# A change to a kernel

A Trainium2 kernel in raw Bass. Each change is traced through the code before it is run; then its result is given, and at the end why.

## The inputs

From the reference program:

~~~python
kernel_name = 'mk_prb_d2_jaxref_r8_2739e7'
~~~

The reference program's inputs, by name, type and shape:

~~~text
L0_attn_hidden_states: float32 [4, 512, 256]
L0_attn_w_qkv: float32 [768, 256]
L0_attn_b_qkv: float32 [768]
L0_attn_w_out: float32 [256, 256]
L0_attn_b_out: float32 [256]
L0_ffn_gate_weight: float32 [16, 256]
L0_ffn_w_gate: float32 [16, 256, 176]
L0_ffn_w_up: float32 [16, 256, 176]
L0_ffn_w_down: float32 [16, 176, 256]
L0_ffn_ws_gate: float32 [256, 352]
L0_ffn_ws_up: float32 [256, 352]
L0_ffn_ws_down: float32 [352, 256]
L1_attn_w_qkv: float32 [384, 256]
L1_attn_b_qkv: float32 [384]
L1_attn_w_out: float32 [256, 256]
L1_attn_b_out: float32 [256]
L1_ffn_W1: float32 [7, 256, 256]
L1_ffn_Wg: float32 [7, 256, 256]
L1_ffn_W2: float32 [7, 256, 256]
L1_ffn_Ws1: float32 [256, 256]
L1_ffn_Wsg: float32 [256, 256]
L1_ffn_Ws2: float32 [256, 256]
L1_ffn_gate_w: float32 [256, 7]
L1_ffn_gate_b: float32 [7]
L1_ffn_biases: float32 [7]
~~~

## The kernel

This version passes the check below. Parts that the changes do not touch are left out, as marked.

~~~python
import concourse.bass as bass
from concourse import mybir
from contextlib import ExitStack
P = 128
B, S, H = 4, 512, 256
T = B * S
TT = T // P
KH = H // P
QT = S // P
# ... lines 10 to 16 stand in the diff
NG, R, HD = 8, 4, 8
EPS = 1e-5
LN_COLS = 2 * (E0 + 1)
LN_COLS1 = 2 * (E1 + 1)
AW0 = KH * 3 * H + KH * H + KH * E0
AW1 = KH * (H + 2 * NG * HD) + KH * H + KH * (E1 + 1)
# ... lines 23 to 64 stand in the diff
        def carve(tensor):
            at = [0]
# ... lines 67 to 85 left out
        (w0_hi, w0_lo), _ = attention_weights(AW0, 3 * H, E0)
# ... lines 87 to 90 left out
        tr, tf = carve(work_r), carve(work_f)
# ... lines 92 to 98 left out
        tr, tf = carve(work_r), carve(work_f)
# ... lines 100 to 107 left out
        pt = [tf(R, S) for _ in range(2)]
        ot = tf(S)
# ... lines 110 to 128 stand in the diff
        s_dve, s_xb, s_ve, s_rt = sem("s_dve"), sem("s_xb"), sem("s_ve"), sem("s_rt")
        s_xn, s_xnT, s_xh, s_xl = sem("s_xn"), sem("s_xnT"), sem("s_xh"), sem("s_xl")
        s_lg, s_ex, s_exd = sem("s_lg"), sem("s_ex"), sem("s_exd")
        s_gw, s_gt, s_wt = sem("s_gw"), sem("s_gt"), sem("s_wt")
        s_lc, s_g0, s_g1 = sem("s_lc"), sem("s_g0"), sem("s_g1")
        a_pj, a_hi, a_lo, a_vt, a_vx = sem("a_pj"), sem("a_hi"), sem("a_lo"), sem("a_vt"), sem("a_vx")
        a_vh, a_vl, a_sc, a_m, a_n = sem("a_vh"), sem("a_vl"), sem("a_sc"), sem("a_m"), sem("a_n")
        a_e, a_r, a_p, a_pt, a_ph, a_pl = (sem(n) for n in ("a_e", "a_r", "a_p", "a_pt", "a_ph", "a_pl"))
        a_cx, a_ch, a_cl, a_o, a_y = (sem(n) for n in ("a_cx", "a_ch", "a_cl", "a_o", "a_y"))
# ... lines 138 to 143 stand in the diff
        b_km = sem("b_km")
        b_pv, b_ot, b_ox, b_rc, b_on, b_nt = (sem(n) for n in ("b_pv", "b_ot", "b_ox", "b_rc", "b_on", "b_nt"))
        b_nh, b_nl, b_o, b_y = (sem(n) for n in ("b_nh", "b_nl", "b_o", "b_y"))
        block = ctx.enter_context(nc.Block())
# ... lines 148 to 156 stand in the diff
            if s == NG + 1:
                return {"maxima": 1, "values": 4, "stack_k": 6, "stack_q": 9, "outputs": 14, "project": QT * R}
# ... lines 159 to 162 left out
        def _(sp):
            for b in range(B):
                sp.dma_start(x[:, b * QT:(b + 1) * QT, :],
                             x_in[b * S:(b + 1) * S, :].rearrange("(t p) h -> p t h", p=P)).then_inc(s_x[b], 16)
# ... lines 167 to 183 stand in the diff
        @block.gpsimd
        def _(pool):
            nc.gpsimd.memset(zero[:, 0:1], 0.0).then_inc(s_zero, 1)
            nc.gpsimd.memset(zero[:, 1:2], -0.5).then_inc(s_zero, 1)
            pool.wait_ge(s_zero, 2)
            def high(o, i):
                return nc.gpsimd.tensor_tensor(o, i, zero[:, 0:1].broadcast_to([P, i.shape[1]]), ALU.add)
# ... lines 191 to 196 left out
            def add_bias(layer):
                pool.wait_ge(s_xn, (layer + 1) * TT)
                nc.gpsimd.tensor_tensor(x[:], x[:], bo[layer].unsqueeze(1).broadcast_to([P, TT, H]),
                                        ALU.add).then_inc(s_xb, 1)
            def split_tile(layer, f, wh):
                fw_hi, fw_lo = fw[layer]
                high(fw_hi[:, f, :], raw[:, f * WS:(f + 1) * WS]).then_inc(s_wh, 1)
                pool.wait_ge(s_wh, wh)
                nc.gpsimd.tensor_tensor(fw_lo[:, f, :], raw[:, f * WS:f * WS + WT],
                                        fw_hi[:, f, 0:WT].bitcast(f32), ALU.subtract).then_inc(s_split, 1)
# ... lines 207 to 227 left out
            def key_copies(b, g):
                pool.wait_ge(b_ks, b * NG + (g + 1))
                for r in range(R):
# ... lines 231 to 255 stand in the diff
                nc.tensor.matmul(o, w_hi, x_hi, start=first, stop=False)
                nc.tensor.matmul(o, w_hi, x_lo, start=False, stop=False)
                return nc.tensor.matmul(o, w_lo, x_hi, start=False, stop=last)
            def tokens_t(layer, b):
                pe.wait_ge(s_xn, layer * TT + (b + 1) * QT)
# ... lines 261 to 265 left out
            def logits(layer, b, o):
                gate_hi, gate_lo = (w0_hi[2], w0_lo[2]) if layer == 0 else (w1_hi[2], w1_lo[2])
                tok = slice(b * S, (b + 1) * S)
# ... lines 269 to 278 left out
            def to_tokens(bank, y_hi, y_lo, w_hi, w_lo, first, last):
                for t in range(QT):
                    tok = slice(t * P, (t + 1) * P)
                    ins = mm3(psum[:, bank + t // 2, (t % 2) * H:(t % 2 + 1) * H], y_hi[:, tok], y_lo[:, tok],
                              w_hi, w_lo, first and t % 2 == 0, last and t % 2 == 1)
                return ins
            def gating_transposes(layer, cols):
                pe.wait_ge(s_gw, B + layer)
                for t in range(TT):
                    ins = nc.tensor.transpose(psum[:, 4 - layer + t // 4, (t % 4) * P:(t % 4 + 1) * P],
                                              gw[:, t * cols:t * cols + P].bitcast(f32), ident)
                ins.then_inc(s_gt, 1)
# ... lines 291 to 459 left out
            def stage(b, s, last):
# ... lines 461 to 463 left out
                for i in range(QT * R):
# ... lines 465 to 504 left out
                        stack_q(s + 1)
# ... lines 506 to 512 stand in the diff
                        logits(1, n, psum[:, 4 + n, :])
                if not front:
                    values(b, s - 1, QT - 2)
                    values(b, s - 1, QT - 1)
            def sequence(b, last):
# ... lines 518 to 524 stand in the diff
            tokens_t(1, 2)
            pe.wait_ge(s_split, SPLIT_A1)
# ... lines 527 to 539 left out
            pe.wait_ge(b_qs, 1)
            stage(0, 0, False)
# ... lines 542 to 554 stand in the diff
                                                  on[:, b * QT + t, k * P:(k + 1) * P], ident)
                    ins.then_inc(b_nt, 1)
            for b in range(B):
                tok = slice(b * S, (b + 1) * S)
                pe.wait_ge(b_nl, 2 * b + 2)
                for i in range(KH):
# ... lines 561 to 568 stand in the diff
                return nc.scalar.copy(o, i)
            def high_parts(layer, b):
                for k in range(KH):
                    act.wait_ge(s_xnT, layer * 2 * B + b * KH + k + 1)
                    copy(xt_hi[:, k, b * S:(b + 1) * S], psum[:, xt_bank(layer, b, k), :]).then_inc(s_xh, 1)
            def normalised(layer, b):
                act.wait_ge(s_nm, layer * B + b + 1)
                for t in range(b * QT, (b + 1) * QT):
                    nc.scalar.activation(xn[:, t, :], x[:, t, :], ACT.Identity, scale=rs[:, 4, t:t + 1],
                                         bias=rs[:, 7, t:t + 1]).then_inc(s_xn, 1)
# ... lines 579 to 581 left out
            def gating_exp(ne, count, n):
                act.wait_ge(s_ex, count)
                nc.scalar.activation(pr[:, 0:n, 0:ne], pr[:, 0:n, 0:ne], ACT.Exp).then_inc(s_exd, 1)
            def gating_weights(layer):
                act.wait_ge(s_gt, layer + 1)
                copy(wt[:, :].rearrange("p (a b) -> p a b", a=B), psum[:, 4 - layer:8 - layer, :]).then_inc(s_wt, 1)
# ... lines 588 to 665 left out
            def outputs(b, g):
# ... lines 667 to 669 left out
                copy(ot[:], psum[:, 7, :]).then_inc(b_ot, 1)
            def stage(b, s, last):
                back, stacks = s >= 1, not (last and s >= NG - 1)
# ... lines 673 to 681 stand in the diff
                            act.wait_ge(b_st, b * (2 * NG * QT) + ((g * QT + t) * 2 + h + 1))
                            if g * QT + t >= 2:
                                act.wait_ge(b_pv, b * (NG * QT) + (g * QT + t - 1))
                            nc.scalar.activation(pt[t % 2][:, 2 * h:2 * h + 2, :], psum[:, 3 + 2 * h:5 + 2 * h, :],
                                                 ACT.Exp, scale=float(HD) ** -0.5).then_inc(b_ex, 1)
# ... lines 687 to 715 left out
            logits(1, 1, psum[:, 5, :])
            stack_q(0, 1)
# ... lines 718 to 734 stand in the diff
            done = [0]
            def then(ins):
                done[0] += 1
                ins.then_inc(s_dve, 1)
                dve.wait_ge(s_dve, done[0])
# ... lines 740 to 748 left out
            def root(layer, b):
# ... lines 750 to 756 left out
                v.scalar_tensor_tensor(out=rs[:, 7, tiles], in0=mv[:, tiles, 0], scalar=-1.0, in1=rstd,
                                       op0=ALU.mult, op1=ALU.mult).then_inc(s_nm, 1)
            def low_parts(layer, b):
                for k in range(KH):
                    dve.wait_ge(s_xh, layer * 2 * B + b * KH + k + 1)
                    tok = slice(b * S, (b + 1) * S)
# ... lines 763 to 772 stand in the diff
                    v.tensor_copy(lg[:, :, 0:ne], logits).then_inc(s_lc, 1)
                else:
                    v.tensor_tensor(lg[:, :, 0:ne], logits, gate_b.unsqueeze(1).broadcast_to([P, TT, ne]),
                                    ALU.add).then_inc(s_lc, 1)
                dve.wait_ge(s_lc, layer + 1)
            def gating(layer, ne, top, count, tiles, n, chain, base):
                step = [0]
                assert layer == 1 or n == QT
                def then(ins):
                    step[0] += 1
                    ins.then_inc(chain, 1)
                    dve.wait_ge(chain, base + step[0])
# ... lines 785 to 790 left out
                def exponents():
                    if layer == 0:
                        then(v.tensor_copy(l, lg[:, tiles, 0:ne]))
                    then(v.reduce_max(sm5, l, AX.X))
                    v.tensor_tensor(p, l, col(sm5), ALU.subtract).then_inc(s_ex, 1)
# ... lines 796 to 824 left out
            def add_to_tokens(tiles, bank):
                return v.tensor_tensor(x[:, tiles, :], x[:, tiles, :],
                                       psum[:, bank:bank + 2, :].rearrange("p c (t h) -> p (c t) h", h=H), ALU.add)
# ... lines 828 to 939 left out
            def normalise(b, g):
# ... lines 941 to 944 left out
                v.tensor_tensor(on[:, bass.ts(b, QT), g * 32:(g + 1) * 32].rearrange("p t (r d) -> p t r d", d=HD),
                                o[:, :, 0:HD].rearrange("p (t r) d -> p t r d", r=R),
                                rec[:].rearrange("p (t r) -> p t r", r=R).unsqueeze(3).broadcast_to([P, QT, R, HD]),
# ... lines 948 to 965 stand in the diff
                    if s == NG + 1 and i == turn["values"] + 1:
# ... lines 967 to 987 left out
            v.memset(rec[:], 0.0).then_inc(b_on, 1)
# ... lines 989 to 998 stand in the diff
                stage(B - 1, s, True)
            normalise(B - 1, NG - 1)
            for n in range(2 * B):
                dve.wait_ge(b_nh, n + 1)
                b, k = n // KH, n % KH
                v.tensor_tensor(on_lo[:, k, b * S:(b + 1) * S], psum[:, n, :], on_hi[:, k, b * S:(b + 1) * S].bitcast(f32),
                                ALU.subtract).then_inc(b_nl, 1)
            dve.wait_ge(s_xb, 2)
# ... lines 1007 to 1013 stand in the diff
    from concourse.bass_utils import run_bass_kernel_spmd
    a = {k: np.ascontiguousarray(v) for k, v in inputs.items()}
    zeros = lambda *s: np.zeros(s, np.float32)
    def halves(w):
        return w.reshape(KH, P, -1).transpose(1, 0, 2).reshape(P, -1)
# ... lines 1019 to 1024 left out
    def ffn(gate, up, down, groups, nf, hidden_expert, experts):
        tiles = groups * nf
# ... lines 1027 to 1038 left out
    def wide(w):
        return w.transpose(1, 0, 2).reshape(H, -1)
    pad = G0 * NF0 * P - E0 * F0 - FS0
    ffn0 = ffn(np.concatenate([wide(a["L0_ffn_w_gate"]), a["L0_ffn_ws_gate"], zeros(H, pad)], 1),
# ... lines 1043 to 1052 stand in the diff
            for slot, part in enumerate((0, 0, 1)):
# ... lines 1054 to 1057 left out
                    selk[g * HD + d, part, g, 32 * r + slot * HD + d] = 1.0
    sel = np.concatenate([selq.reshape(P, -1), selk.reshape(P, -1)], 1)
    const = zeros(P, CF)
    const[:, 0:P] = np.eye(P, dtype=np.float32)
# ... lines 1062 to 1067 stand in the diff
        const[:, P + 1 + E0 * E0 + e * E1:P + 1 + E0 * E0 + e * E1 + e] = 1.0
    bias = np.concatenate([columns(a["L0_attn_b_qkv"]), columns(a["L1_attn_b_qkv"]),
                           np.broadcast_to(a["L1_ffn_gate_b"], (P, E1)),
                           np.broadcast_to(a["L1_ffn_biases"], (P, E1)),
# ... lines 1072 to 1078 stand in the diff
        arrays[f"in_{name}"] = np.ascontiguousarray(value)
        args.append(nc.dram_tensor(f"in_{name}", value.shape, mybir.dt.float32, kind="ExternalInput").ap())
    args.append(nc.dram_tensor("out_0", (T, H), mybir.dt.float32, kind="ExternalOutput").ap())
# ... lines 1082 to 1084 left out
~~~

## The check

Each version is built for the chip and then run in the instruction-level simulator with its race detector on. The run must end, and the outputs must be finite and agree with the reference within bounds. A version can fail by a data race, a semaphore race, a deadlock, NaN or inf, wrong values, a read of memory that it has not written, or a refusal by the build. The simulator fills memory that was never written with NaN and refuses most reads of bytes that still belong to an earlier tile. The race detector takes semaphore waits and drains, with what follows from them, as order. Queue order serves between TensorE's matmuls and transposes, except in the row-tile case below; on another engine it does not order a compute instruction's write after an earlier compute instruction's read, whatever the distance. It also counts as data races, when nothing orders them, two engines on one PSUM bank and 32-partition quadrant, reads included; two matmuls from different row tiles of one tiling mode into one bank and quadrant; and two Pool instructions in which different Q7 cores both read or both write the same 16 partitions, the cores being counted from each operand's start partition. A wait on an engine's compute instruction covers its earlier compute instructions. Most reads of SBUF or PSUM bytes last written under another tensor's name are refused, padding included.

## Change 1, to the kernel above

~~~diff
--- before.py
+++ after.py
@@ -10,7 +10,11 @@
 E0, TOP0, F0, FS0 = 16, 4, 176, 352
 E1, TOP1, F1 = 7, 3, 256
 NF0, G0 = 5, 5
-NF1, G1 = 4, 4
+NFS1 = F1 // 128
+NB1 = T * TOP1 // P + E1 - 1
+WD = 2 * KH * P + H
+WE1 = KH * 2 * WD
+NCH1 = (E1 + 1) * KH
 WC = 2 * KH * P
 WT = WC + H
 WS = WT + P
@@ -23,42 +27,87 @@
 NSELQ = 2 * 4 * P
 NSELK = 2 * NG * P
 GATE_STEPS = 12
-CF = P + 1 + E0 * E0 + E1 * E1 + R
+CF0 = P + 1 + E0 * E0 + E1 * E1 + R
+NJ = T // P
+CF = CF0 + 2 * P + 16 + 80 + NJ
+SBUF0 = 16512
 BF = 6 + 3 + 2 * E1 + 2 * H
-def program(nc, x_in, aw0_in, aw1_in, sel_in, ffn0_in, ffn1_in, const_in, bias_in, out):
+def program(nc, x_in, aw0_in, aw1_in, sel_in, ffn0_in, moe1_in, const_in, bias_in, out):
     f32, f32r = mybir.dt.float32, mybir.dt.float32r
     ALU, ACT, AX = mybir.AluOpType, mybir.ActivationFunctionType, mybir.AxisListType
     ctx = ExitStack()
     with ctx:
-        def sb(name, shape, dt=f32):
-            return ctx.enter_context(nc.sbuf_tensor(name, shape, dt))
+        i32, u32 = mybir.dt.int32, mybir.dt.uint32
+        def place(name, col, shape, dt=f32):
+            return nc.alloc_sbuf_tensor_at(name, shape, dt, offset=SBUF0 + 4 * col)
         def sem(name):
             return ctx.enter_context(nc.semaphore(name))
-        x = sb("x", [P, TT, H])
-        xn = sb("xn", [P, TT, H])
-        xt_hi = sb("xt_hi", [P, KH, T], f32r)
-        xt_lo = sb("xt_lo", [P, KH, T], f32r)
-        wt = sb("wt", [P, T], f32r)
-        raw = sb("raw", [P, NF0 * WS])
-        awr = sb("awr", [P, max(2 * AW0, 2 * AW1 + NSELQ + NSELK)], f32r)
-        const = sb("const", [P, CF])
-        bias = sb("bias", [P, BF])
-        st = sb("st", [P, TT, 6])
-        mv = sb("mv", [P, TT, 2])
-        zero = sb("zero", [P, 2])
-        rs = sb("rs", [P, 8, TT])
-        lg = sb("lg", [P, TT, E0])
-        pr = sb("pr", [P, TT, E0])
-        rank = sb("rank", [P, TT, E0])
-        gw = sb("gw", [P, TT * LN_COLS + P], f32r)
-        work_r = sb("work_r", [P, 13824], f32r)
-        work_f = sb("work_f", [P, 7760])
+        XT, WT0, RAW, AWR = 4096, 12288, 14336, 18816
+        XN = AWR + 5664
+        WORK = XN + 4096
+        TAIL = WORK + 13824 + 7760
+        x = place("x", 0, [P, TT, H])
+        xt_hi = place("xt_hi", XT, [P, KH, T], f32r)
+        xt_lo = place("xt_lo", XT + 4096, [P, KH, T], f32r)
+        wt = place("wt", WT0, [P, T], f32r)
+        raw = place("raw", RAW, [P, NF0 * WS])
+        awr = place("awr", AWR, [P, 5664], f32r)
+        xn = place("xn", XN, [P, TT, H])
+        work_r = place("work_r", WORK, [P, 13824], f32r)
+        work_f = place("work_f", WORK + 13824, [P, 7760])
+        const = place("const", TAIL, [P, CF])
+        bias = place("bias", TAIL + 808, [P, BF])
+        st = place("st", TAIL + 1344, [P, TT, 6])
+        mv = place("mv", TAIL + 1440, [P, TT, 2])
+        zero = place("zero", TAIL + 1472, [P, 2])
+        rs = place("rs", TAIL + 1480, [P, 8, TT])
+        lg = place("lg", TAIL + 1608, [P, TT, E0])
+        pr = place("pr", TAIL + 1864, [P, TT, E0])
+        rank = place("rank", TAIL + 2120, [P, TT, E0])
+        gw = place("gw", TAIL + 2376, [P, TT * LN_COLS + P], f32r)
+        on = place("on", RAW, [P, TT, H])
+        slot = place("slot", TAIL + 2376, [P, TT * TOP1], i32)
+        wk = place("wk", TAIL + 2424, [P, TT * TOP1])
+        eid = place("eid", TAIL + 2472, [P, 64], i32)
+        r8 = place("r8", WT0, [P, TT, 8])
+        m8 = place("m8", WT0 + 128, [P, TT, 8])
+        i8 = place("i8", WT0 + 256, [P, TT, 8], u32)
+        fi = place("fi", WT0 + 384, [P, TT, TOP1])
+        oh = place("oh", WT0 + 432, [P, TT, TOP1, E1])
+        mask = place("mask", WT0 + 768, [P, TT, E1])
+        tmp = place("tmp", WT0 + 880, [P, TT, TOP1, E1])
+        scan = [place(f"scan{i}", WT0 + 1216 + 184 * i, [P, 25, E1]) for i in range(2)]
+        base = place("base", WT0 + 1584, [P, TT, E1])
+        small = place("small", WT0 + 1696, [P, 64])
+        cmpb = place("cmpb", WT0, [P, NB1 * E1])
+        stage1 = place("stage1", WT0, [P, 2, WD])
+        wexp = place("wexp", XN, [P, E1 * WE1], f32r)
+        wsh = place("wsh", AWR + 2 * AW1, [P, NFS1, 2, WD], f32r)
+        on_hi = place("on_hi", TAIL - 8192, [P, KH, T], f32r)
+        on_lo = place("on_lo", TAIL - 4096, [P, KH, T], f32r)
+        xb = place("xb", RAW, [P, 3, H])
+        xbh = place("xbh", RAW + 768, [P, 2, KH, P], f32r)
+        xbl = place("xbl", RAW + 1280, [P, 2, KH, P], f32r)
+        sgb = place("sgb", RAW + 1792, [P, 2, F1])
+        hb = place("hb", RAW + 2304, [P, 2, F1])
+        hbh = place("hbh", RAW + 2816, [P, 2, KH, P], f32r)
+        hbl = place("hbl", RAW + 3328, [P, 2, KH, P], f32r)
+        yb = place("yb", RAW + 3840, [P, 2, H])
+        yg = place("yg", XN, [P, TT * TOP1, H])
+        h1_hi = place("h1_hi", XN + 4 * WE1, [P, 4, S], f32r)
+        h1_lo = place("h1_lo", XN + 4 * WE1 + 2048, [P, 4, S], f32r)
+        sg1 = place("sg1", XN + 4 * WE1 + 4096, [P, 2, S])
+        hh1 = place("hh1", XN + 4 * WE1 + 5120, [P, 2, S])
         psum = ctx.enter_context(nc.psum_tensor("psum", [P, 8, 512], f32))
         ident = const[:, 0:P]
         kone = const[:, P:P + 1]
         low0 = const[:, P + 1:P + 1 + E0 * E0]
-        low1 = const[:, P + 1 + E0 * E0:CF - R]
-        head_rows = const[:, CF - R:CF]
+        low1 = const[:, P + 1 + E0 * E0:CF0 - R]
+        head_rows = const[:, CF0 - R:CF0]
+        before, ones = const[:, CF0:CF0 + P], const[:, CF0 + P:CF0 + 2 * P]
+        numbers = const[:, CF0 + 2 * P:CF0 + 2 * P + 16]
+        blocks = const[:, CF0 + 2 * P + 16:CF0 + 2 * P + 96]
+        fills = const[:, CF0 + 2 * P + 96:CF]
         bq0, bq1 = bias[:, 0:6], bias[:, 6:9]
         gate_b, route_b = bias[:, 9:9 + E1], bias[:, 9 + E1:9 + 2 * E1]
         bo = [bias[:, BF - (2 - i) * H:BF - (1 - i) * H] for i in range(2)]
@@ -110,19 +159,14 @@
         mx = tf(2, QT * R)
         rec = tf(QT * R)
         ks = tf(S)
-        tr = carve(work_r[:, 13824 - 2 * KH * T:13824])
-        on_hi, on_lo = tr(KH, T), tr(KH, T)
-        on = xn
         tf = carve(work_f)
-        fw = []
-        for nf in (NF0, NF1):
-            tiles = carve(work_r)(nf, WS + WT)
-            fw.append((tiles[:, :, 0:WS], tiles[:, :, WS:WS + WT]))
+        tiles = carve(work_r)(NF0, WS + WT)
+        fw = [(tiles[:, :, 0:WS], tiles[:, :, WS:WS + WT])]
         tr = carve(work_r[:, NF0 * (WS + WT):13824])
         h_hi, h_lo = tr(4, S), tr(4, S)
         sg, su, hh = tf(2, S), tf(2, S), tf(2, S)
         compared = [[work_f[:, a + i * n:a + (i + 1) * n] for i in range(2)]
-                    for a, n in ((KH * S + QT * S + 4 * QT, QT * E0 * E0), (6192, TT * E1 * E1))]
+                    for a, n in ((KH * S + QT * S + 4 * QT, QT * E0 * E0),)]
         s_x, s_c = [sem(f"s_xin{b}") for b in range(B)], sem("s_c")
         s_lt, s_lx, s_zero, s_nm = (sem(n) for n in ("s_lt", "s_lx", "s_zero", "s_nm"))
         s_raw, s_split, s_wh = sem("s_raw"), sem("s_split"), sem("s_wh")
@@ -138,6 +182,15 @@
         f_gu, f_s, f_p, f_h, f_hi, f_lo, f_dn, f_y = (
             [sem(f"{n}{i}") for i in range(2)] for n in ("f_gu", "f_s", "f_p", "f_h", "f_hi", "f_lo", "f_dn", "f_y"))
         s_out = sem("s_out")
+        m_mask, m_pre, m_tot, m_slot = sem("m_mask"), sem("m_pre"), sem("m_tot"), sem("m_slot")
+        m_init, m_scat = sem("m_init"), sem("m_scat")
+        m_raw, m_own, m_whi, m_wlo = [sem(f"m_raw{i}") for i in range(2)], sem("m_own"), sem("m_whi"), sem("m_wlo")
+        m_xb, m_st = [sem(f"m_xb{i}") for i in range(3)], [sem(f"m_st{i}") for i in range(2)]
+        m_tx, m_xh, m_xl, m_u, m_sg, m_h = (sem(n) for n in ("m_tx", "m_xh", "m_xl", "m_u", "m_sg", "m_h"))
+        m_th, m_hh, m_hl, m_d, m_y = (sem(n) for n in ("m_th", "m_hh", "m_hl", "m_d", "m_y"))
+        m_gat, m_fin = [sem(f"m_gat{b}") for b in range(B)], sem("m_fin")
+        xg = nc.dram_tensor("xg", (NB1 * P, H), f32, kind="Internal").ap()
+        yg_out = nc.dram_tensor("yg_out", (NB1 * P, H), f32, kind="Internal").ap()
         b_pj, b_kv, b_hi, b_lo, b_vt, b_va = (sem(n) for n in ("b_pj", "b_kv", "b_hi", "b_lo", "b_vt", "b_va"))
         b_sq, b_qs, b_sk, b_ks, b_sn, b_mx = (sem(n) for n in ("b_sq", "b_qs", "b_sk", "b_ks", "b_sn", "b_mx"))
         b_m1, b_m2, b_mt, b_qm, b_st, b_ex = (sem(n) for n in ("b_m1", "b_m2", "b_mt", "b_qm", "b_st", "b_ex"))
@@ -148,9 +201,10 @@
         SPLIT_A0 = 1
         SPLIT_F0 = SPLIT_A0
         SPLIT_A1 = SPLIT_F0 + G0 * NF0 + 1
-        SPLIT_F1 = SPLIT_A1
         def xt_bank(layer, b, k):
             return 2 * k + b if layer == 1 and b < 2 else 2 * b + k
+        def routes(b, s):
+            return isinstance(b, int) and b == 0 and s == NG
         def turns(s, following):
             if following and s == NG - 1:
                 return {"maxima": 1, "project": 4, "stack_k": 7, "stack_q": 10, "outputs": 14}
@@ -167,17 +221,45 @@
             sp.dma_start(const[:], const_in).then_inc(s_c, 16)
             sp.dma_start(bias[:], bias_in).then_inc(s_c, 16)
             sp.dma_start(raw[:, 0:AW0], aw0_in).then_inc(s_raw, 16)
+            sp.wait_ge(s_split, SPLIT_A0)
+            for r in range(0, NB1 * P, T):
+                n = min(T, NB1 * P - r)
+                sp.dma_start(xg[r:r + n, :], x_in[0:n, :]).then_inc(m_init, 16)
             with sp.Fori(0, G0) as g:
                 sp.wait_ge(s_split, g * NF0 + SPLIT_F0)
                 sp.dma_start(raw[:], ffn0_in[bass.ts(g, P), :]).then_inc(s_raw, 16)
             sp.wait_ge(s_split, SPLIT_F0 + G0 * NF0)
             sp.dma_start(raw[:, 0:AW1], aw1_in).then_inc(s_raw, 16)
             sp.dma_start(raw[:, AW1:AW1 + NSELQ + NSELK], sel_in).then_inc(s_raw, 16)
-            with sp.Fori(0, G1) as g:
-                sp.wait_ge(s_split, g * NF1 + SPLIT_F1)
-                sp.dma_start(raw[:, 0:NF1 * WS], ffn1_in[bass.ts(g, P), :]).then_inc(s_raw, 16)
+            def load_weights(n):
+                if n < 2:
+                    sp.wait_ge(m_slot, 1)
+                else:
+                    sp.wait_ge(m_wlo, n - 1)
+                sp.dma_start(stage1[:, n % 2, :], moe1_in[n * P:(n + 1) * P, :]).then_inc(m_raw[n % 2], 16)
+            def load_block(i):
+                if i == 0:
+                    sp.wait_ge(m_scat, 16 * TT * TOP1)
+                    sp.wait_ge(b_nt, 2 * B)
+                if i >= 3:
+                    sp.wait_ge(m_tx, i - 2)
+                sp.dma_start(xb[:, i % 3, :], xg[i * P:(i + 1) * P, :]).then_inc(m_xb[i % 3], 16)
+            for n in range(6):
+                load_weights(n)
+            for i in range(3):
+                load_block(i)
+            for n in range(6, 9):
+                load_weights(n)
+            for i in range(NB1 + 2):
+                if i + 9 < NCH1:
+                    load_weights(i + 9)
+                if i >= 2:
+                    sp.wait_ge(m_y, i - 1)
+                    sp.dma_start(yg_out[(i - 2) * P:(i - 1) * P, :], yb[:, i % 2, :]).then_inc(m_st[i % 2], 16)
+                if 3 <= i + 1 < NB1:
+                    load_block(i + 1)
             for b in range(B):
-                sp.wait_ge(f_y[1], (G1 - 1) * B + b + 2)
+                sp.wait_ge(m_fin, b + 1)
                 sp.dma_start(out[b * S:(b + 1) * S, :].rearrange("(t p) h -> p t h", p=P),
                              x[:, b * QT:(b + 1) * QT, :]).then_inc(s_out, 16)
             sp.wait_ge(s_out, 16 * B)
@@ -231,25 +313,45 @@
                     ins = nc.gpsimd.tensor_tensor(km[g % 4][:, r, :], ks, head_rows[:, r:r + 1].broadcast_to([P, S]),
                                                   ALU.mult)
                 ins.then_inc(b_km, 1)
-            for g in range(NG):
-                key_copies(0, g)
-                if g == 1:
-                    add_bias(1)
-            with pool.Fori(1, B) as b:
+            def scatter(t, k):
+                nc.gpsimd.indirect_dma_start(xg, bass.IndirectOffsetOnAxis(ap=slot[:, t * TOP1 + k:t * TOP1 + k + 1], axis=0),
+                                             xn[:, t, :], None).then_inc(m_scat, 16)
+            def gather(t, k):
+                nc.gpsimd.indirect_dma_start(yg[:, t * TOP1 + k, :], None, yg_out,
+                                             bass.IndirectOffsetOnAxis(ap=slot[:, t * TOP1 + k:t * TOP1 + k + 1], axis=0)
+                                             ).then_inc(m_gat[t // QT], 16)
+            def chunk(n):
+                if n < E1 * KH:
+                    w = wexp[:, n * 2 * WD:(n + 1) * 2 * WD]
+                    return w[:, 0:WD], w[:, WD:2 * WD]
+                return wsh[:, n - E1 * KH, 0, :], wsh[:, n - E1 * KH, 1, :]
+            for b in range(B):
                 for g in range(NG):
                     key_copies(b, g)
-            pool.wait_ge(s_raw, (G0 + 4) * 16)
-            pool.wait_ge(b_st, 2 * B * NG * QT)
-            pool.wait_ge(s_gw, B + 1)
-            for f in range(NF1):
-                if (f + 1) * (WS + WT) > 13824 - 2 * KH * T:
-                    pool.wait_ge(b_o, B)
-                split_tile(1, f, 2 + G0 * NF0 + f + 1)
-            for g in range(1, G1):
-                pool.wait_ge(s_raw, g * 16 + (G0 + 4) * 16)
-                for f in range(NF1):
-                    pool.wait_ge(f_dn[1], g * (B * NF1) + (f + 1 - NF1))
-                    split_tile(1, f, g * NF1 + (2 + G0 * NF0 + f + 1))
+                    if b == 0 and g == 1:
+                        add_bias(1)
+                    u = b * NG + g - 12
+                    if u == 0:
+                        pool.wait_ge(m_slot, 1)
+                        pool.wait_ge(m_init, 16 * -(-NB1 * P // T))
+                    if 0 <= u < TT:
+                        for k in range(TOP1):
+                            scatter(u, k)
+            pool.wait_ge(m_scat, 16 * TT * TOP1)
+            for n in range(NCH1):
+                w_hi, w_lo = chunk(n)
+                if n < 2:
+                    pool.wait_ge(m_raw[n], 16)
+                    high(w_hi, stage1[:, n, :]).then_inc(m_own, 1)
+                    pool.wait_ge(m_own, n + 1)
+                else:
+                    pool.wait_ge(m_whi, n - 1)
+                nc.gpsimd.tensor_tensor(w_lo, stage1[:, n % 2, :], w_hi.bitcast(f32), ALU.subtract).then_inc(m_wlo, 1)
+            for i in range(2):
+                pool.wait_ge(m_st[i], 16 * (NB1 // 2))
+            for t in range(TT):
+                for k in range(TOP1):
+                    gather(t, k)
         @block.tensor
         def _(pe):
             def mm3(o, w_hi, w_lo, x_hi, x_lo, first, last):
@@ -506,7 +608,15 @@
                     if i == turn["outputs"] and s >= 2:
                         if stacks:
                             pe.wait_ge(b_qs, b * NG + (s + 2))
+                        if routes(b, s):
+                            pe.wait_ge(m_tot, 1)
                         outputs_t(b, s - 2)
+                    if routes(b, s) and i == 12:
+                        pe.wait_ge(b_qs, b * NG + (s + 2))
+                        pe.wait_ge(m_mask, 1)
+                        m = mask[:].rearrange("p t e -> p (t e)")
+                        nc.tensor.matmul(psum[:, 0, 0:TT * E1], before, m, start=True, stop=True)
+                        nc.tensor.matmul(psum[:, 0, 256:256 + TT * E1], ones, m, start=True, stop=True).then_inc(m_pre, 1)
                     if s == 0 and i in (3, 6, 9, 12):
                         n = (3, 6, 9, 12).index(i)
                         pe.wait_ge(s_xl, 2 * B + (6 if n < 2 else 8))
@@ -518,7 +628,6 @@
                 for s in range(2, NG + (1 if last else 2)):
                     stage(b, s, last)
                 if last:
-                    gating_transposes(1, LN_COLS1)
                     pe.wait_ge(b_on, b * NG + NG)
                     outputs_t(b, NG - 1)
             tokens_t(1, 1)
@@ -542,13 +651,12 @@
             logits_by_token(1)
             pe.wait_ge(s_lc, 2)
             stage(0, 1, False)
-            with pe.Fori(0, B - 1) as b:
+            sequence(0, False)
+            with pe.Fori(1, B - 1) as b:
                 sequence(b, False)
             sequence(B - 1, True)
             pe.wait_ge(b_on, B * NG + 1)
             for b in range(B):
-                if b == 1:
-                    pe.wait_ge(s_wt, 2)
                 for k in range(KH):
                     for t in range(QT):
                         ins = nc.tensor.transpose(psum[:, 2 * b + k, t * P:(t + 1) * P],
@@ -561,8 +669,92 @@
                     ins = to_tokens(2 * b, on_hi[:, i, tok], on_lo[:, i, tok], w1_hi[1][:, i, :], w1_lo[1][:, i, :],
                                     i == 0, i == KH - 1)
                 ins.then_inc(b_o, 1)
-            pe.wait_ge(b_y, 2)
-            feed_forward(1, NF1, G1, SPLIT_F1, lambda: pe.wait_ge(b_y, B))
+            def block_t(i):
+                pe.wait_ge(m_xb[i % 3], 16 * (i // 3 + 1))
+                if i < 2:
+                    pe.wait_ge(b_y, 2)
+                else:
+                    pe.wait_ge(m_xl, i - 1)
+                for c in range(KH):
+                    ins = nc.tensor.transpose(psum[:, 2 + i % 2, c * P:(c + 1) * P], xb[:, i % 3, c * P:(c + 1) * P], ident)
+                ins.then_inc(m_tx, 1)
+            def block_up(i, off):
+                if i < E1:
+                    pe.wait_ge(m_wlo, KH * (i + 1))
+                pe.wait_ge(m_xl, i + 1)
+                if i >= 2:
+                    pe.wait_ge(m_h, i - 1)
+                for c in range(KH):
+                    hi, lo = (wexp[:, bass.ds(off + (c * 2 + q) * WD, 2 * F1)] for q in range(2))
+                    nc.tensor.matmul(psum[:, i % 2, :], xbh[:, i % 2, c, :], hi, start=c == 0, stop=False)
+                    nc.tensor.matmul(psum[:, i % 2, :], xbh[:, i % 2, c, :], lo, start=False, stop=False)
+                    ins = nc.tensor.matmul(psum[:, i % 2, :], xbl[:, i % 2, c, :], hi, start=False, stop=c == KH - 1)
+                ins.then_inc(m_u, 1)
+            def hidden_t(i):
+                pe.wait_ge(m_h, i + 1)
+                if i < 2:
+                    pe.wait_ge(b_y, 3)
+                else:
+                    pe.wait_ge(m_hl, i - 1)
+                for c in range(KH):
+                    ins = nc.tensor.transpose(psum[:, 4 + i % 2, c * P:(c + 1) * P], hb[:, i % 2, c * P:(c + 1) * P], ident)
+                ins.then_inc(m_th, 1)
+            def block_down(i, off):
+                pe.wait_ge(m_hl, i + 1)
+                if i < 2:
+                    pe.wait_ge(b_y, B)
+                else:
+                    pe.wait_ge(m_y, i - 1)
+                for c in range(KH):
+                    hi, lo = (wexp[:, bass.ds(off + ((c * 2 + q) * WD + 2 * F1), H)] for q in range(2))
+                    o = psum[:, 6 + i % 2, 0:H]
+                    nc.tensor.matmul(o, hbh[:, i % 2, c, :], hi, start=c == 0, stop=False)
+                    nc.tensor.matmul(o, hbh[:, i % 2, c, :], lo, start=False, stop=False)
+                    ins = nc.tensor.matmul(o, hbl[:, i % 2, c, :], hi, start=False, stop=c == KH - 1)
+                ins.then_inc(m_d, 1)
+            offs = {}
+            block_t(0)
+            block_t(1)
+            for i in range(NB1 + 2):
+                if i < NB1:
+                    offs[i] = pe.value_load(eid[0:1, i:i + 1], min_val=0, max_val=(E1 - 1) * WE1)
+                    block_up(i, offs[i])
+                if 0 <= i - 1 < NB1:
+                    hidden_t(i - 1)
+                if i + 2 < NB1:
+                    block_t(i + 2)
+                if i >= 2:
+                    block_down(i - 2, offs[i - 2])
+            def shared_up(j):
+                k, f = j // NFS1, j % NFS1
+                if j == 0:
+                    pe.wait_ge(m_wlo, NCH1)
+                    pe.wait_ge(m_h, NB1)
+                    pe.wait_ge(m_xl, NB1)
+                if j >= 2:
+                    pe.wait_ge(f_h[1], j - 1)
+                tok = slice(k * S, (k + 1) * S)
+                for c in range(2):
+                    for i in range(KH):
+                        col = slice((c * KH + i) * P, (c * KH + i + 1) * P)
+                        ins = mm3(psum[:, 2 * c + j % 2, :], wsh[:, f, 0, col], wsh[:, f, 1, col],
+                                  xt_hi[:, i, tok], xt_lo[:, i, tok], i == 0, i == KH - 1)
+                ins.then_inc(f_gu[1], 1)
+            def shared_down(j):
+                k, f = j // NFS1, j % NFS1
+                pe.wait_ge(f_lo[1], j + 1)
+                if j == 0:
+                    pe.wait_ge(m_y, NB1)
+                elif f == 0:
+                    pe.wait_ge(f_y[1], k)
+                to_tokens(6, h1_hi[:, j % 4, :], h1_lo[:, j % 4, :], wsh[:, f, 0, WC:WT], wsh[:, f, 1, WC:WT],
+                          f == 0, f == NFS1 - 1).then_inc(f_dn[1], 1)
+            shared_up(0)
+            shared_up(1)
+            for j in range(B * NFS1):
+                if j + 2 < B * NFS1:
+                    shared_up(j + 2)
+                shared_down(j)
         @block.scalar
         def _(act):
             def copy(o, i):
@@ -673,9 +865,9 @@
                 following = not last and s >= 1
                 if s >= 2:
                     outputs(b, s - 2)
-                if last and s == NG:
-                    gating_exp(E1, B + 1, TT)
                 for t in range(QT):
+                    if isinstance(b, int) and (b, s, t) == (0, 2, 1):
+                        gating_exp(E1, B + 1, TT)
                     if back:
                         g = s - 1
                         for h in range(2):
@@ -718,17 +910,68 @@
             for b in range(2, B):
                 logits(1, b, psum[:, 4 + b, :])
             stage(0, 1, False)
-            with act.Fori(0, B - 1) as b:
+            for s in range(2, NG + 2):
+                stage(0, s, False)
+            with act.Fori(1, B - 1) as b:
                 for s in range(2, NG + 2):
                     stage(b, s, False)
             for s in range(2, NG + 1):
                 stage(B - 1, s, True)
-            gating_weights(1)
+            def weights_high(n):
+                act.wait_ge(m_raw[n % 2], 16 * (n // 2 + 1))
+                if n >= 11:
+                    act.wait_ge(b_o, B)
+                if n < E1 * KH:
+                    o = wexp[:, n * 2 * WD:n * 2 * WD + WD]
+                else:
+                    o = wsh[:, n - E1 * KH, 0, :]
+                copy(o, stage1[:, n % 2, :]).then_inc(m_whi, 1)
             for n in range(2 * B):
                 act.wait_ge(b_nt, n + 1)
                 b, k = n // KH, n % KH
                 copy(on_hi[:, k, b * S:(b + 1) * S], psum[:, n, :]).then_inc(b_nh, 1)
-            feed_forward(1, NF1, G1)
+            for n in range(2, 6):
+                weights_high(n)
+            def block_high(i):
+                act.wait_ge(m_tx, i + 1)
+                if i >= 2:
+                    act.wait_ge(m_u, i - 1)
+                copy(xbh[:, i % 2].rearrange("p c t -> p (c t)"), psum[:, 2 + i % 2, 0:H]).then_inc(m_xh, 1)
+            def block_silu(i):
+                act.wait_ge(m_u, i + 1)
+                if i >= 2:
+                    act.wait_ge(m_h, i - 1)
+                nc.scalar.activation(sgb[:, i % 2, :], psum[:, i % 2, 0:F1], ACT.Silu).then_inc(m_sg, 1)
+            def hidden_high(i):
+                act.wait_ge(m_th, i + 1)
+                if i >= 2:
+                    act.wait_ge(m_d, i - 1)
+                copy(hbh[:, i % 2].rearrange("p c t -> p (c t)"), psum[:, 4 + i % 2, 0:F1]).then_inc(m_hh, 1)
+            def block_out(i):
+                act.wait_ge(m_d, i + 1)
+                if i >= 2:
+                    act.wait_ge(m_st[i % 2], 16 * (i // 2))
+                copy(yb[:, i % 2, :], psum[:, 6 + i % 2, 0:H]).then_inc(m_y, 1)
+            block_high(0)
+            block_high(1)
+            for n in range(6, 9):
+                weights_high(n)
+            for i in range(NB1 + 2):
+                if i + 9 < NCH1:
+                    weights_high(i + 9)
+                if i < NB1:
+                    block_silu(i)
+                if 0 <= i - 1 < NB1:
+                    hidden_high(i - 1)
+                if i + 2 < NB1:
+                    block_high(i + 2)
+                if i >= 2:
+                    block_out(i - 2)
+            for j in range(B * NFS1):
+                act.wait_ge(f_gu[1], j + 1)
+                nc.scalar.activation(sg1[:, j % 2, :], psum[:, j % 2, :], ACT.Silu).then_inc(f_s[1], 1)
+                act.wait_ge(f_h[1], j + 1)
+                copy(h1_hi[:, j % 4, :], hh1[:, j % 2, :]).then_inc(f_hi[1], 1)
         @block.vector
         def _(dve):
             v = nc.vector
@@ -763,10 +1006,11 @@
                     v.tensor_tensor(xt_lo[:, k, tok], psum[:, xt_bank(layer, b, k), :], xt_hi[:, k, tok].bitcast(f32),
                                     ALU.subtract).then_inc(s_xl, 1)
             def take_logits(layer, ne):
-                ne1 = ne + 1
-                then(v.memset(gw[:].bitcast(mybir.dt.uint32), 0))
-                then(v.memset(gw[:, 0:TT * 2 * ne1].rearrange("p (t c) -> p t c", c=2 * ne1)[:, :, ne:ne1].bitcast(f32),
-                              1.0))
+                if layer == 0:
+                    ne1 = ne + 1
+                    then(v.memset(gw[:].bitcast(mybir.dt.uint32), 0))
+                    then(v.memset(gw[:, 0:TT * 2 * ne1].rearrange("p (t c) -> p t c", c=2 * ne1)[:, :, ne:ne1].bitcast(f32),
+                                  1.0))
                 dve.wait_ge(s_lx, layer + 1)
                 logits = psum[:, 4:8, :].rearrange("p b (t e) -> p (b t) e", e=P)[:, :, 0:ne]
                 if layer == 0:
@@ -948,18 +1192,19 @@
                                 ALU.mult).then_inc(b_on, 1)
             def stage(b, s, last):
                 front, following = not (last and s == NG), not last and s >= 1
-                if not front:
-                    exponents, comparisons, weights = gating(1, E1, TOP1, B + 1, slice(0, TT), TT, s_g1, 0)
-                    exponents()
                 turn = turns(s, following)
+                first = isinstance(b, int) and b == 0
                 for i in range(QT * R):
+                    if first and 3 <= s < NG:
+                        next(to_mask, None)
+                    if routes(b, s) and i == 13:
+                        place_totals()
+                    if first and s > NG:
+                        next(to_slots, None)
                     if i == turn["maxima"] + 1 and s >= 1:
                         dve.wait_ge(b_mt, b * NG + s)
                         v.tensor_tensor(qm[(s - 1) % 2], psum[:, 0, :], qs[(s - 1) % 2].bitcast(f32),
                                         ALU.add).then_inc(b_qm, 1)
-                        if not front:
-                            comparisons()
-                            weights()
                     if front:
                         dve.wait_ge(b_sn, b * NP + (s * QT * R + i + 1))
                         v.reduce_max(mx[:, s % 2, i:i + 1], psum[:, 1 + i % 2, :], AX.X).then_inc(b_mx, 1)
@@ -989,10 +1234,132 @@
             values_by_key(0, psum[:, 3, :])
             low_parts(1, B - 2)
             low_parts(1, B - 1)
+            def note(ins):
+                done[0] += 1
+                ins.then_inc(s_dve, 1)
+            def noted():
+                dve.wait_ge(s_dve, done[0])
+            pe1, mx1, sm1 = pr[:, :, 0:E1], rs[:, 5, :], rs[:, 6, :]
+            per_token = lambda c: c.unsqueeze(2).broadcast_to([P, TT, E1])
+            cnt, nblk, first_block = scan[0][:, 24, :], small[:, 0:E1], small[:, 16:16 + E1]
+            def exponents1():
+                then(v.reduce_max(mx1, lg[:, :, 0:E1], AX.X))
+                v.tensor_tensor(pe1, lg[:, :, 0:E1], per_token(mx1), ALU.subtract).then_inc(s_ex, 1)
+            def mask_steps():
+                note(v.memset(r8[:], -3.0e38))
+                yield
+                dve.wait_ge(s_exd, B + 1)
+                note(v.reduce_sum(sm1, pe1, AX.X))
+                yield
+                noted()
+                note(v.reciprocal(mx1, sm1))
+                yield
+                noted()
+                note(v.tensor_tensor(pe1, pe1, per_token(mx1), ALU.mult))
+                yield
+                noted()
+                note(v.tensor_tensor(r8[:, :, 0:E1], pe1, route_b.unsqueeze(1).broadcast_to([P, TT, E1]), ALU.add))
+                yield
+                noted()
+                for t in range(TT):
+                    note(v.max(m8[:, t, :], r8[:, t, :]))
+                    yield
+                    noted()
+                    note(v.max_index(i8[:, t, :], m8[:, t, :], r8[:, t, :]))
+                    yield
+                noted()
+                note(v.tensor_copy(fi[:], i8[:, :, 0:TOP1]))
+                yield
+                noted()
+                note(v.tensor_tensor(oh[:].rearrange("p t k e -> p (t k) e"),
+                                     fi[:].rearrange("p t k -> p (t k)").unsqueeze(2).broadcast_to([P, TT * TOP1, E1]),
+                                     numbers[:, 0:E1].unsqueeze(1).broadcast_to([P, TT * TOP1, E1]), ALU.is_equal))
+                yield
+                noted()
+                v.reduce_sum(mask[:], oh[:].rearrange("p t k e -> p t e k"), AX.X).then_inc(m_mask, 1)
+                yield
+            def slot_steps():
+                yield
+                noted()
+                for n, d in enumerate((1, 2, 4, 8)):
+                    a, c = scan[n % 2], scan[(n + 1) % 2]
+                    note(v.tensor_tensor(c[:, 8:25, :], a[:, 8:25, :], a[:, 8 - d:25 - d, :], ALU.add))
+                    yield
+                    noted()
+                cb = tmp[:].rearrange("p t k e -> p (t k e)")[:, 0:E1 * NJ].rearrange("p (e j) -> p e j", j=NJ)
+                note(v.tensor_tensor(cb, cnt.unsqueeze(2).broadcast_to([P, E1, NJ]),
+                                     fills.unsqueeze(1).broadcast_to([P, E1, NJ]), ALU.is_gt))
+                yield
+                noted()
+                note(v.reduce_sum(nblk, cb, AX.X))
+                yield
+                noted()
+                ce = cb.rearrange("p e j -> p (e j)")[:, 0:E1 * E1].rearrange("p (a b) -> p a b", b=E1)
+                note(v.tensor_tensor(ce, low1.rearrange("p (a b) -> p a b", b=E1),
+                                     nblk.unsqueeze(1).broadcast_to([P, E1, E1]), ALU.mult))
+                yield
+                noted()
+                note(v.reduce_sum(first_block, ce, AX.X))
+                yield
+                noted()
+                note(v.tensor_tensor(base[:], base[:], scan[0][:, 8:24, :], ALU.add))
+                yield
+                noted()
+                note(v.scalar_tensor_tensor(out=base[:], in0=first_block.unsqueeze(1).broadcast_to([P, TT, E1]),
+                                            scalar=float(P), in1=base[:], op0=ALU.mult, op1=ALU.add))
+                yield
+                noted()
+                note(v.tensor_tensor(tmp[:], oh[:], base[:].unsqueeze(2).broadcast_to([P, TT, TOP1, E1]), ALU.mult))
+                yield
+                noted()
+                note(v.reduce_sum(fi[:], tmp[:], AX.X))
+                yield
+                noted()
+                note(v.tensor_copy(slot[:], fi[:].rearrange("p t k -> p (t k)")))
+                yield
+                note(v.tensor_tensor(tmp[:], oh[:], pe1.unsqueeze(2).broadcast_to([P, TT, TOP1, E1]), ALU.mult))
+                yield
+                noted()
+                weight = wk[:].rearrange("p (t k) -> p t k", k=TOP1)
+                note(v.reduce_sum(weight, tmp[:], AX.X))
+                yield
+                noted()
+                note(v.reduce_sum(mx1, weight, AX.X))
+                yield
+                noted()
+                note(v.reciprocal(sm1, mx1))
+                yield
+                noted()
+                note(v.tensor_tensor(weight, weight, sm1.unsqueeze(2).broadcast_to([P, TT, TOP1]), ALU.mult))
+                yield
+                at = cmpb[0:1, :].rearrange("p (b e) -> p b e", e=E1)
+                noted()
+                note(v.tensor_tensor(at, blocks[0:1, 0:NB1].unsqueeze(2).broadcast_to([1, NB1, E1]),
+                                     first_block[0:1].unsqueeze(1).broadcast_to([1, NB1, E1]), ALU.is_ge))
+                yield
+                noted()
+                note(v.reduce_sum(small[0:1, 0:NB1], at, AX.X))
+                yield
+                noted()
+                v.tensor_scalar(eid[0:1, 0:NB1], small[0:1, 0:NB1], -1.0, float(WE1), ALU.add, ALU.mult).then_inc(m_slot, 1)
+                yield
+            def place_totals():
+                note(v.memset(scan[0][:], 0.0))
+                note(v.memset(scan[1][:], 0.0))
+                noted()
+                dve.wait_ge(m_pre, 1)
+                note(v.tensor_copy(scan[0][:, 9:25, :], psum[:, 0, 256:256 + TT * E1].rearrange("p (t e) -> p t e", e=E1)))
+                v.tensor_copy(base[:], psum[:, 0, 0:TT * E1].rearrange("p (t e) -> p t e", e=E1)).then_inc(m_tot, 1)
+                dve.wait_ge(m_tot, 1)
+            to_mask, to_slots = mask_steps(), slot_steps()
             stage(0, 0, False)
             take_logits(1, E1)
-            stage(0, 1, False)
-            with dve.Fori(0, B - 1) as b:
+            exponents1()
+            for s in range(1, NG + 2):
+                stage(0, s, False)
+            for _ in to_slots:
+                pass
+            with dve.Fori(1, B - 1) as b:
                 for s in range(2, NG + 2):
                     stage(b, s, False)
             for s in range(2, NG + 1):
@@ -1007,7 +1374,56 @@
             for b in range(B):
                 dve.wait_ge(b_o, b + 1)
                 add_to_tokens(slice(b * QT, (b + 1) * QT), 2 * b).then_inc(b_y, 1)
-            feed_forward(1, NF1, G1)
+            def block_low(i):
+                dve.wait_ge(m_xh, i + 1)
+                v.tensor_tensor(xbl[:, i % 2].rearrange("p c t -> p (c t)"), psum[:, 2 + i % 2, 0:H],
+                                xbh[:, i % 2].rearrange("p c t -> p (c t)").bitcast(f32), ALU.subtract).then_inc(m_xl, 1)
+            def block_hidden(i):
+                dve.wait_ge(m_sg, i + 1)
+                if i >= 2:
+                    dve.wait_ge(m_th, i - 1)
+                v.tensor_tensor(hb[:, i % 2, :], sgb[:, i % 2, :], psum[:, i % 2, F1:2 * F1], ALU.mult).then_inc(m_h, 1)
+            def hidden_low(i):
+                dve.wait_ge(m_hh, i + 1)
+                v.tensor_tensor(hbl[:, i % 2].rearrange("p c t -> p (c t)"), psum[:, 4 + i % 2, 0:F1],
+                                hbh[:, i % 2].rearrange("p c t -> p (c t)").bitcast(f32), ALU.subtract).then_inc(m_hl, 1)
+            block_low(0)
+            block_low(1)
+            for i in range(NB1 + 1):
+                if i < NB1:
+                    block_hidden(i)
+                if i >= 1:
+                    hidden_low(i - 1)
+                if i + 2 < NB1:
+                    block_low(i + 2)
+            def add_shared(k):
+                dve.wait_ge(f_dn[1], (k + 1) * NFS1)
+                add_to_tokens(slice(k * QT, (k + 1) * QT), 6).then_inc(f_y[1], 1)
+            def combine(b):
+                dve.wait_ge(m_gat[b], 16 * QT * TOP1)
+                dve.wait_ge(f_y[1], b + 1)
+                for k in range(TOP1):
+                    if k:
+                        noted()
+                    for t in range(b * QT, (b + 1) * QT):
+                        n = t * TOP1 + k
+                        ins = v.scalar_tensor_tensor(out=x[:, t, :], in0=yg[:, n, :], scalar=wk[:, n:n + 1], in1=x[:, t, :],
+                                                     op0=ALU.mult, op1=ALU.add)
+                        if k < TOP1 - 1:
+                            note(ins)
+                ins.then_inc(m_fin, 1)
+            dve.wait_ge(b_y, B)
+            for j in range(B * NFS1):
+                dve.wait_ge(f_s[1], j + 1)
+                v.tensor_tensor(hh1[:, j % 2, :], sg1[:, j % 2, :], psum[:, 2 + j % 2, :], ALU.mult).then_inc(f_h[1], 1)
+                if j % NFS1 == 0 and j:
+                    add_shared(j // NFS1 - 1)
+                dve.wait_ge(f_hi[1], j + 1)
+                v.tensor_tensor(h1_lo[:, j % 4, :], hh1[:, j % 2, :], h1_hi[:, j % 4, :].bitcast(f32),
+                                ALU.subtract).then_inc(f_lo[1], 1)
+            add_shared(B - 1)
+            for b in range(B):
+                combine(b)
 def kernel(**inputs):
     import numpy as np
     import concourse.bacc as bacc
@@ -1043,10 +1459,10 @@
                np.concatenate([wide(a["L0_ffn_w_up"]), a["L0_ffn_ws_up"], zeros(H, pad)], 1),
                np.concatenate([a["L0_ffn_w_down"].reshape(-1, H), a["L0_ffn_ws_down"], zeros(pad, H)], 0),
                G0, NF0, lambda i: min(i // F0, E0), E0)
-    ffn1 = ffn(np.concatenate([wide(a["L1_ffn_W1"]), a["L1_ffn_Ws1"]], 1),
-               np.concatenate([wide(a["L1_ffn_Wg"]), a["L1_ffn_Wsg"]], 1),
-               np.concatenate([a["L1_ffn_W2"].reshape(-1, H), a["L1_ffn_Ws2"]], 0),
-               G1, NF1, lambda i: i // F1, E1)
+    experts1 = np.concatenate([a["L1_ffn_W1"], a["L1_ffn_Wg"], a["L1_ffn_W2"]], 2).reshape(E1 * KH * P, WD)
+    shared1 = np.concatenate([np.concatenate([halves(a["L1_ffn_Ws1"][:, f:f + P]), halves(a["L1_ffn_Wsg"][:, f:f + P]),
+                                              a["L1_ffn_Ws2"][f:f + P]], 1) for f in range(0, F1, P)], 0)
+    moe1 = np.concatenate([experts1, shared1], 0)
     selq, selk = zeros(P, 2, 4, P), zeros(P, 2, NG, P)
     for r in range(R):
         for d in range(HD):
@@ -1062,6 +1478,12 @@
     for r in range(R):
         const[32 * r:32 * r + 32, CF - R + r] = 1.0
         const[32 * r + 3 * HD:32 * r + 3 * HD + 2, P] = 1.0
+    const[:, CF0:CF0 + P] = np.triu(np.ones((P, P), np.float32), 1)
+    const[:, CF0 + P:CF0 + 2 * P] = 1.0
+    const[:, CF0 + 2 * P:CF0 + 2 * P + 16] = np.arange(16)
+    const[:, CF0 + 2 * P + 16:CF0 + 2 * P + 96] = np.arange(80)
+    const[:, CF0 + 2 * P + 96:CF] = np.arange(NJ) * P
+    const[:, CF0 + 2 * P + 96] = -1.0
     for e in range(E0):
         const[:, P + 1 + e * E0:P + 1 + e * E0 + e] = 1.0
     for e in range(E1):
@@ -1072,7 +1494,7 @@
                            np.broadcast_to(a["L0_attn_b_out"], (P, H)),
                            np.broadcast_to(a["L1_attn_b_out"], (P, H))], 1)
     host = {"x": a["L0_attn_hidden_states"].reshape(T, H), "aw0": aw0, "aw1": aw1, "sel": sel,
-            "ffn0": ffn0, "ffn1": ffn1, "const": const, "bias": bias}
+            "ffn0": ffn0, "moe1": moe1, "const": const, "bias": bias}
     nc = bacc.Bacc("TRN2", target_bir_lowering=False, num_devices=1)
     arrays, args = {}, []
     for name, value in host.items():
~~~

### Trace

**Step 1. Hunks in order.**
- Constants: `NF1, G1` go; `NFS1`, `NB1`, `WD`, `WE1`, `NCH1` come. `CF` is renamed `CF0` and a wider `CF = CF0 + 2 * P + 16 + 80 + NJ` is made.
- Tensors: every SBUF tensor is placed by hand. New tensors lie over `wt`, `raw`, `xn`, the work area, `gw` and `awr`. `head_rows` becomes `const[:, CF0 - R:CF0]`.
- Semaphores `m_*` and DRAM `xg`, `yg_out`.
- SP: fills `xg`, loads 16 weight chunks into `stage1`, blocks into `xb`, stores `yb`.
- Pool: key copies unrolled, scatters, weight low parts, gathers.
- PE: counts in bank 0, transposes of blocks in banks 2/3 and 4/5, up in 0/1, down in 6/7, shared expert.
- Act: early `gating_exp`, `weights_high`, block copies.
- DVE: mask and slot generators, block work, `combine`.
- Host: `moe1` replaces `ffn1`; new columns of `const` are filled.

**Step 2. Does the placement fit?** `WC` = 512, `WT` = 768, `WS` = 896, so `raw` is 4480 columns and 14336 + 4480 = 18816 = `AWR`. `AW1` = 768 + 512 + 16 = 1296, and 2592 + 1024 + 2048 = 5664. `XN` = 24480, `WORK` = 28576, `TAIL` = 28576 + 21584 = 50160. The last tensor, `gw`, holds 16*34 + 128 = 672 columns and ends at 50160 + 3048 = 53208. In bytes that is 212832 + 16512 = 229344. The Trainium skill's SBUF page gives 224 KiB active, 229376 bytes, so 32 bytes remain. `const` needs 438 + 256 + 96 + 16 = 806 of 808 columns and `bias` 535 of 536. It fits.

**Step 3. Do weight chunks overwrite live data?** `WD` = 768, a chunk is 1536 columns, `WE1` = 3072. Chunks 0 and 1 lie in `xn`; Pool writes them after `pool.wait_ge(m_scat, 16 * TT * TOP1)`, when the scatters have read `xn`. Act writes chunks 2 to 10 after all `b_nt` waits, hence after attention. Chunk 10 ends at 24480 + 16896 = 41376, below `on_hi` at 41968. Chunk 11 crosses it, and `if n >= 11: act.wait_ge(b_o, B)` covers that. Chunks 14 and 15 are `wsh`, which fills `awr` from column 2592 to 2592 + 3072 = 5664, behind the same wait. These overlays are ordered.

**Step 4. `stage1` and the routing scratch.** `stage1` covers `WT0` to 1536, over `r8` through part of `scan`. Its first load waits `m_slot` 1, which follows the last routing instruction. Load n ≥ 2 waits `m_wlo` n-1; that means the low part of chunk n-2 is done. Pool had waited `m_whi` for the high read of that slot, or `m_own` for chunks 0 and 1. Closed. `cmpb` takes 54*7 = 378 columns over `r8`, `m8` and `i8`, whose values were already consumed into `fi` and `oh`.

**Step 5. DMA counts.** `NB1` = 48 + 6 = 54; `xg` has 6912 rows, so four fills, and Pool waits 16*4. Scatters total 48, waited at 768. Each `m_st` counter gets 27 stores; Pool waits 16*27. Each `m_gat[b]` gets 12 gathers, waited at 192. These waits take full totals, so the early-completion trap of shared semaphores does not apply to them. For `xb`, slot i % 3 reloads after `m_tx` i-2, so its earlier contents were transposed.

**Step 6. Block pipeline.** At i = 0: `block_up(0)` waits `m_wlo` 2 and `m_xl` 1. At i = 2: bank 0 is reused after `m_h` 1; `m_h` follows both the Silu read and the multiply. `block_t(2)` waits `m_xl` 1 for bank 2. `block_down(2)` waits `m_y` 1 for bank 6. At i = 55: `block_down(53)` waits `m_hl` 54. No cycle appears; Act reaches `weights_high(9)` only when `b_o` is not yet required, and chunk 11 needs `b_o`, which PE has issued before the blocks. The PE order agrees with this.

**Step 7. Slot arithmetic.** `scan[0]` rows 9 to 24 hold the tile totals and rows below are zero. Shifts 1, 2, 4, 8 stay in rows 0 to 24 and end in `scan[0]`. Row 24 is the total. `fills` starts with -1, so each expert gets at least one block, at most 54 in sum. The first block number times 128, plus prior counts, gives unique rows. `(count - 1) * WE1` is exact in fp32. Sound.

**Step 8. Who fills each column of `const`?** The new masks: `before` is strictly upper triangular, which as the stationary operand counts earlier tokens. `ones`, `numbers`, `blocks` and `fills` are written by the new host lines. What about `head_rows`? The device now reads columns `CF0 - R:CF0`, that is 434 to 437. The host line, kept as context, is `const[32 * r:32 * r + 32, CF - R + r] = 1.0`. `CF` is now 806, so this writes 802 to 805, and `const[:, CF0 + 2 * P + 96:CF] = np.arange(NJ) * P` later overwrites columns 790 to 805.

Does another line fill 434 to 437? The identity covers 0 to 127 and the `kone` line column 128. The `E0` loop ends before 385. The `E1` loop starts at 385 and with e = 6 reaches at most 385 + 42 + 5 = 432. The new lines start at 438. Thus 434 to 437 stay at their `zeros(P, CF)` value.

**Step 9. Follow those zeros.** `key_copies` computes `km[g % 4][:, r, :]` as `ks` times `head_rows[:, r:r + 1]`. All four head copies become 0 in every group. The key rows that bring in the maximum are masked too. The PE score lines are left out, but `km` is the per-head key operand made here for them. Scores of 0 go through `ACT.Exp` as 1, so layer 1 attention weighs all tokens equally. Results are finite, the denominator is about 512, and the context is a plain mean of the values. That is a large departure, carried by `b_o` into `x` and the output. `xn` was formed earlier, so routing is unaffected.

**Step 10. Remaining places.** `slot` lies over `gw`, whose layer 0 readers finished and whose layer 1 transpose is removed along with its `s_wt` wait. `value_load` of `eid` follows `block_t(0)`, whose `m_xb` wait descends from `m_scat` and so from `m_slot`. `yg` over the expert weights is gathered only after all 54 stores, hence after all down matmuls. `h1_hi` at `XN + 4 * WE1` starts above `yg`'s 12288 columns exactly.

**Step 11. Weighing.** No ordering, space or deadlock fault was found in the printed lines. The host column mismatch is certain on every schedule and raises no error of its own. The forecast is finite outputs that disagree with the reference.

Verdict before the run: it gives wrong values (chance of passing: 4 in 100).

### Result

The version deadlocked.

~~~text
DeadlockException: Deadlock detected!
simulate(): machine quiescent with 11 timeline(s) still parked — deadlock:
  Core 0: ACT waits for PE, PE waits for SP, SP waits for ACT.
  The program has branches, so an instruction said to be still to come may never run.
  Core 0: ACT is stuck at I-11700 (EventSemaphore, just before kernel.py:761): m_tx (Sem183) is 3 and must be >= 4. PE I-5820 (Matmult, kernel.py:679) would add 1, but comes 2 instructions after I-5818, where PE is stuck; 50 more instructions would add to it.
  Core 0: PE is stuck at I-5818 (EventSemaphore, just before kernel.py:679): m_xb0 (Sem178) is 16 and must be >= 32. SP I-171 (DMACopy, kernel.py:246) would add 16, but comes 1 instruction after I-169, where SP is stuck; 16 more instructions would add to it.
  Core 0: SP is stuck at I-169 (DMACopy, kernel.py:258): m_y (Sem193) is 0 and must be >= 1. ACT I-11714 (TensorCopy, kernel.py:761) would add 1, but comes 9 instructions after I-11700, where ACT is stuck; 53 more instructions would add to it.
  Core 0: PL is stuck at I-864 (TensorTensor, k
~~~

## Trying a fix

ACT needs m_tx 4 for `block_high(3)`, PE needs m_xb0 32 for `block_t(3)`, and SP needs m_y 1 before its first `yg_out` store; the Pool line is cut. PE and ACT handle block i + 2 before `block_down(i - 2)` and `block_out(i - 2)`. SP's new loop waits `m_y` i - 1 first and loads only block i + 1 afterwards. So block 3 waits for output 0, which both engines place after block 4. SP must issue block i + 2 ahead of that wait; three `xb` slots suffice, since `load_block` waits `m_tx`. Reordering SP alone leaves both compute pipelines intact. Trace step 8's separate fault also needs mending: the host writes the head masks at `CF - R + r`, while `head_rows` reads from `CF0 - R`.

~~~diff
--- before.py
+++ after.py
@@ -254,9 +254,9 @@
                 if i + 9 < NCH1:
                     load_weights(i + 9)
+                if 3 <= i + 2 < NB1:
+                    load_block(i + 2)
                 if i >= 2:
                     sp.wait_ge(m_y, i - 1)
                     sp.dma_start(yg_out[(i - 2) * P:(i - 1) * P, :], yb[:, i % 2, :]).then_inc(m_st[i % 2], 16)
-                if 3 <= i + 1 < NB1:
-                    load_block(i + 1)
             for b in range(B):
                 sp.wait_ge(m_fin, b + 1)
@@ -1477,5 +1477,5 @@
     const[:, 0:P] = np.eye(P, dtype=np.float32)
     for r in range(R):
-        const[32 * r:32 * r + 32, CF - R + r] = 1.0
+        const[32 * r:32 * r + 32, CF0 - R + r] = 1.0
         const[32 * r + 3 * HD:32 * r + 3 * HD + 2, P] = 1.0
     const[:, CF0:CF0 + P] = np.triu(np.ones((P, P), np.float32), 1)
~~~

Block 3 is issued at i = 1 and block 4 at i = 2, before `m_y` 1 is awaited. Load i + 2 waits `m_tx` i, which PE reaches three iterations earlier, so no cycle remains and every slot has been read. Blocks 3 to 53 still load once each, leaving the `m_xb` totals unchanged. The mask columns 434 to 437 become ones again. The remaining risk is a race or value fault later in the block, shared or gather phases, none of which had completed. Chance of passing: 77 in 100.

The patched version passed the check.

The run confirms that the ring is gone and that both hunks together pass, the patched version not having been run on a chip. It does not test the mask hunk alone. That hunk restores ones in columns 434 to 437 only in the 32 rows of each head, not in whole columns. The patch cures the fault: it adds no wait, keeps the `xb` guard and gives up no part of the change. PE and Act could instead take each new block one trip later, behind that trip's output, at the price of lookahead; this was not run.

## Why change 1 failed

A queue held at a wait does not reach its later increments while it is held; this follows from the code's program order. The old SP group loop waited only on `s_split` and stored no results. A chip would hang too: the Trainium skill's page on debugging hangs names an unsatisfiable set of waits as a cause. For the masks, host and device must name the same columns, and both formerly used `CF - R`.

The trace in hindsight. Step 6 went wrong with "No cycle appears". It checked bank reuse and the `b_o` wait, but never placed SP's loop beside those of PE and Act. Step 5 had examined the `xb` reload only for safe overwriting, not for whether the load is issued in time. Writing trips i = 1 and i = 2 of PE and Act next to trip i = 2 of SP shows the ring. Step 11 repeated the error by finding no deadlock.

The column mismatch of Steps 8 and 9 is real in the printed code, and the patched version mends it with `CF0 - R + r`. What it would do to the outputs was not run, because the deadlock ended the first run and both faults were mended together. Forecasting wrong values as the result missed the deadlock that comes first.

To carry over. When a change adds a software pipeline over several queues, write the first trips of each queue side by side, and check that every prefetch is issued before any wait, in its own queue, on a result that needs the prefetched block or stands behind its consumer. A wait that protects a slot from overwriting says nothing about this.
